# A change to a kernel

A Trainium2 kernel in raw Bass. Each change is traced through the code before it is run; then its result is given, and at the end why.

## The kernel

This version passes the check below. Parts that the changes do not touch are left out, as marked.

~~~python
from contextlib import ExitStack
import concourse.bass as bass
# ... lines 3 to 8 stand in the diff
AX = mybir.AxisListType
P = 128
EPS = 1e-5
# ... lines 12 to 19 stand in the diff
    def link(self, ins):
        self.step(ins)
        self.eng.wait_ge(self.sem, self.base + self.n)
    def enter(self, i, per_pass):
        self.before, self.per = self.base + self.n, per_pass
        self.base, self.n = self.before + i * per_pass, 0
    def leave(self, passes):
        assert self.n == self.per, (self.n, self.per)
        self.base, self.n = self.before + passes * self.per, 0
# ... lines 29 to 31 left out
    for _ in range(3):
# ... lines 33 to 47 left out
def build_layers(nc, x, ctx, Wq0, bq0, Wk0, bk0, Wv0, bv0, Wo0, bo0, gate0, W10, b10, W20, b20,
                 Wq1, Wk1, Wv1, Wo1, bo1, gq1, betaq1, gk1, betak1, gate1, W11, b11, W21, b21, out):
    NB, L, D = x.shape
    S = ctx.shape[1]
    T = NB * L
    NT = T // P
    TB = L // P
    KC = D // P
    E, _, H0 = W10.shape
    H1 = W11.shape[2]
# ... lines 58 to 61 left out
    TILES0 = 2 * T // P + E
    CAP = -(-5 * T // (4 * E))
    CT = CAP // P
    TILES1 = E * CT
    assert CAP % P == 0
    xn_dram = nc.dram_tensor("xn_scratch", (T, D), F32, kind="Internal").ap()
    y0_dram = nc.dram_tensor("y0_scratch", (TILES0 * P, D), F32, kind="Internal").ap()
    xm_dram = nc.dram_tensor("xm_scratch", (T, 2 * D), F32, kind="Internal").ap()
    top = ExitStack()
    with top:
        x_sb = top.enter_context(nc.sbuf_tensor("x_sb", [P, NT, D], F32))
# ... lines 73 to 78 stand in the diff
                    xn_dram, z_all, NB, L, D, S, TB, KC, HEADS, HD0, E)
        with ExitStack() as routes:
            a1 = attention_1_weights(nc, routes, D, KC, INNER)
# ... lines 82 to 96 stand in the diff
                xn_dram, z_all, NB, L, D, S, TB, KC, HEADS, HD, E):
    HM = P // HD
    JT = -(-HM * S // P)
# ... lines 100 to 103 left out
    with ExitStack() as c:
        def sb(name, shape, dt=F32):
            return c.enter_context(nc.sbuf_tensor("a0_" + name, shape, dt))
        def sem(name):
            return c.enter_context(nc.semaphore("a0_" + name))
# ... lines 109 to 120 left out
        x0_in, dve_chain, xn_ready = sem("x0_in"), sem("dve_chain"), sem("xn_ready")
        x_in, ctx_in, w_in, b_in = (sem(n) for n in ("x_in", "ctx_in", "w_in", "b_in"))
        v_moved = [sem(f"v_moved{m}") for m in range(KC)]
        ident_ready, mask_ready, pads_ready = sem("ident_ready"), sem("mask_ready"), sem("pads_ready")
        pool_chain = sem("pool_chain")
# ... lines 126 to 139 left out
        def write(dve, i, h, rows, ready):
            for t, x_tile in enumerate(tiles(i, h)):
                k = TH * h + t
                dve.tensor_scalar(rows[:, k, :], x_tile, mv[:, k, 0:1], rstd[:, k:k + 1],
                                  ALU.subtract, ALU.mult).then_inc(ready, 1)
        with ExitStack() as c2:
            ps = c2.enter_context(nc.psum_tensor("a0_setup", [P, 8, 512], F32))
            block = c2.enter_context(nc.Block())
            @block.sync
            def _(sp):
                sp.dma_start(ctx_sb[:], ctx.rearrange("n s d -> s n d")).then_inc(ctx_in, 16)
                sp.dma_start(x4[:, 0, :, :], x[0].rearrange("(k p) d -> p k d", p=P)).then_inc(x0_in, 16)
                for w, src in ((wk, Wk), (wv, Wv), (wq, Wq), (wo, Wo)):
                    sp.dma_start(w[:], src.rearrange("(k p) n -> p k n", p=P)).then_inc(w_in, 16)
                sp.dma_start(x_sb[:, TB:NB * TB, :], x[1:NB].rearrange("n (k p) d -> p (n k) d", p=P)).then_inc(x_in, 16)
            @block.scalar
            def _(act):
                act.dma_start(bkT[:], bk.rearrange("(m p) -> p m", p=P), allow_slow_non_contiguous=True).then_inc(b_in, 16)
                act.dma_start(bqT[:], bq.rearrange("(m p) -> p m", p=P), allow_slow_non_contiguous=True).then_inc(b_in, 16)
# ... lines 159 to 164 left out
                for m in range(KC):
                    act.wait_ge(kv_done, m + 1)
                    act.activation(kT[:, m, :, :].rearrange("p n s -> p (n s)"), ps[:, 2 + m, 0:NB * S], ACT.Identity,
                                   bias=bkT[:, m:m + 1]).then_inc(k_ready, 1)
# ... lines 169 to 218 left out
        with ExitStack() as c2:
            def sb2(name, shape, dt=F32):
                return c2.enter_context(nc.sbuf_tensor("a0m_" + name, shape, dt))
            def sem2(name):
                return c2.enter_context(nc.semaphore("a0m_" + name))
            gate_sb = sb2("gate", [P, KC, E])
            xn2 = sb2("xn2", [P, TB, D])
            xT, x2T = sb2("xT", [P, KC, L]), sb2("x2T", [P, KC, L])
# ... lines 227 to 235 left out
            scores_done, max_ready, exp_done = sem2("scores_done"), sem2("max_ready"), sem2("exp_done")
# ... lines 237 to 295 left out
            def _(pe):
# ... lines 297 to 315 left out
                def turn(n, kind, u, rows, ready, i):
                    h, k = divmod(u, KC)
                    pe.wait_ge(ready, TB * i + TH * (h + 1))
                    ps = take(n, kind, u)
# ... lines 320 to 322 left out
                def project_q(n, m, h, i):
                    kind = "q0" if m == 0 else "q1"
                    pe.wait_ge(freed["xT"], 4 * i + 2 * h + 2)
                    ps = take(n, kind, h)
# ... lines 327 to 330 left out
                def output(n, w, i):
                    pe.wait_ge(o_moved, KC * i + KC)
                    ps = take(n, "out", w)
                    for t in range(2):
                        c0 = (2 * w + t) * P
# ... lines 336 to 339 left out
                def logits(n, h, i):
                    pe.wait_ge(freed["x2"], 4 * i + 2 * h + 2)
                    ps = take(n, "z", h)
# ... lines 343 to 377 left out
            def _(act):
# ... lines 379 to 393 left out
                def take_q(m, h, i):
                    kind = "q0" if m == 0 else "q1"
                    act.wait_ge(full[kind], 2 * i + h + 1)
                    act.activation(qT[:, m, h * HALF:(h + 1) * HALF], bank(kind, h), ACT.Identity,
                                   bias=bqT[:, m:m + 1]).then_inc(freed[kind], 1)
# ... lines 399 to 434 left out
            def _(dve):
# ... lines 436 to 463 left out
                def row(n):
                    for u in range(U):
# ... lines 466 to 479 left out
                        if u == 3 and has(n + 1) and has(n):
                            dve.wait_ge(chain.sem, chain.base + chain.n)
                            moments(dve, chain, stats, mv, var[:], rstd[:], tmp[:], D)
                        if 4 <= u <= 5 and has(n + 1) and has(n):
                            wait(dve, full["xT"], 4 * (n + 1))
# ... lines 485 to 494 left out
                        if u == 7 and has(n - 1):
                            dve.wait_ge(chain.sem, chain.base + chain.n)
# ... lines 497 to 504 left out
                        for h in range(2):
                            take_logits(h, n - 1)
                dve.sem_inc(freed["z"], per["z"])
# ... lines 508 to 513 stand in the diff
    r = Routes()
    def kept(name, shape, dt=F32):
        return keep.enter_context(nc.sbuf_tensor(f"{tag}_{name}", shape, dt))
    r.gates = [kept(f"gate{k}", [P, NT]) for k in range(K)]
    r.slot = [kept(f"slot{k}", [P, NT + 1], I32) for k in range(K)]
    r.token = kept("token", [P, TILES + 1], I32)
    r.expert = kept("expert", [P, TILES], I32)
    if CAP is not None:
# ... lines 522 to 534 stand in the diff
        hot_all = sb("hot_all", [P, NT, E], BF16)
        m1, m2, m3 = sb("m1", [P, NT]), sb("m2", [P, NT]), sb("m3", [P, NT])
# ... lines 537 to 549 left out
        in_row = [sb(f"in_row{k}", [P, NT, P], BF16) for k in range(K)]
        in_tile = [sb(f"in_tile{k}", [P, NT, GROUPS, TILES], BF16) for k in range(K)]
        in_tile_f = sb("in_tile_f", [P, NT, TILES], BF16)
# ... lines 553 to 561 stand in the diff
        block = c.enter_context(nc.Block())
        @block.sync
        def _(sp):
            load(sp)
        @block.gpsimd
        def _(pool):
            pool.iota(iota_e[:], [[1, E]], base=-E, channel_multiplier=0, allow_small_or_imprecise_dtypes=True)
            pool.iota(iota_p[:], [[1, P]], base=0, channel_multiplier=0, allow_small_or_imprecise_dtypes=True)
            pool.iota(iota_t[:], [[1, TILES]], base=0, channel_multiplier=0, allow_small_or_imprecise_dtypes=True)
            pool.iota(iota_i[:], [[1, NT]], base=0, channel_multiplier=0, allow_small_or_imprecise_dtypes=True)
            pool.iota(own_p[:], [[0, 1]], base=0, channel_multiplier=1, allow_small_or_imprecise_dtypes=True)
            pool.memset(ones_e[:], 1.0)
            pool.memset(r.token[:, TILES:TILES + 1], 0)
            for k in range(K):
# ... lines 576 to 588 stand in the diff
                          skip_group_check=True)
            pe.matmul(rank_ps[:, 0:NT * E], lower[:], h2, start=False, stop=True, skip_group_check=True)
# ... lines 591 to 597 stand in the diff
                                     in_tile[k][:, i, :, :].rearrange("p a t -> p (a t)"),
                                     start=(k == 0 and i == 0), stop=(k == K - 1 and i == NT - 1))
# ... lines 600 to 619 stand in the diff
            left = p
            for k in range(K):
# ... lines 622 to 629 left out
            if K == 2:
# ... lines 631 to 633 left out
                for k in range(K):
                    link(dve.tensor_tensor(r.gates[k][:], r.gates[k][:], m3[:], ALU.mult))
# ... lines 636 to 642 stand in the diff
                link(dve.tensor_scalar(count_t[:], count_i[:], P.bit_length() - 1, None, ALU.logical_shift_right))
                link(dve.tensor_copy(tiles_f[:], count_t[:]))
                link(dve.tensor_tensor_scan(upto[:], ones_e[:], tiles_f[:], 0.0, ALU.mult, ALU.add))
                link(dve.tensor_tensor(first[:], upto[:], tiles_f[:], ALU.subtract))
# ... lines 647 to 651 left out
            for k in range(K):
# ... lines 653 to 681 left out
                if CAP is not None:
                    chain.step(dve.tensor_copy(in_tile[k][:, :, 2, :], in_tile_f[:]))
                    link(dve.tensor_copy(m1[:], r.gates[k][:]))
                    for part in range(3):
                        link(dve.tensor_copy(gate_part[:], m1[:]))
                        chain.step(dve.tensor_tensor(m1[:], m1[:], gate_part[:], ALU.subtract))
                        link(dve.tensor_tensor(in_tile[k][:, :, 3 + part, :], in_tile_f[:],
                                               gate_part[:, :].rearrange("p (i a) -> p i a", a=1)
                                               .to_broadcast([P, NT, TILES]), ALU.mult))
            dve.tensor_copy(tf[:], ti[:]).then_inc(rows_ready, 1)
            link(dve.tensor_tensor(tile_e[:], upto[:, :].rearrange("p (a e) -> p a e", a=1).to_broadcast([P, TILES, E]),
                                   iota_t[:, :].rearrange("p (t a) -> p t a", a=1).to_broadcast([P, TILES, E]),
# ... lines 694 to 700 stand in the diff
            if CAP is not None:
                link(dve.tensor_scalar(token_f[:], token_ps[:, 2 * TILES:3 * TILES], -FAR, FAR, ALU.mult, ALU.add))
                chain.step(dve.tensor_tensor(r.target[:], r.token[:, 0:TILES], token_f[:], ALU.add))
                link(dve.tensor_copy(r.slot_gate[:], token_ps[:, 3 * TILES:4 * TILES]))
# ... lines 705 to 710 stand in the diff
    w = Weights()
    HC = H // P
    def kept(name, shape):
        return keep.enter_context(nc.sbuf_tensor("e0_" + name, shape, F32))
    w.w1, w.w2 = kept("w1", [P, KC, E, H]), kept("w2", [P, HC, E, D])
    w.b1_b, w.b2_b = kept("b1_b", [P, E, H]), kept("b2_b", [P, E, D])
    w.w_in = keep.enter_context(nc.semaphore("e0_w_in"))
    w.loads = KC + HC + 2
    return w
def load_experts_0(sp, w, W1, b1, W2, b2, E, D, H, KC, a1, Wk1):
    for k in range(KC):
        sp.dma_start(w.w1[:, k, :, :], W1[:, k * P:(k + 1) * P, :].rearrange("e p h -> p e h")).then_inc(w.w_in, 16)
    sp.dma_start(w.b1_b[:, :, :].rearrange("p e h -> p (e h)"),
                 b1.rearrange("(a e) h -> a (e h)", a=1).to_broadcast([P, E * H])).then_inc(w.w_in, 16)
    for j in range(H // P):
        sp.dma_start(w.w2[:, j, :, :], W2[:, j * P:(j + 1) * P, :].rearrange("e p d -> p e d")).then_inc(w.w_in, 16)
    sp.dma_start(w.b2_b[:, :, :].rearrange("p e h -> p (e h)"),
                 b2.rearrange("(a e) h -> a (e h)", a=1).to_broadcast([P, E * D])).then_inc(w.w_in, 16)
    sp.dma_start(a1.wk[:], Wk1.rearrange("(k p) n -> p k n", p=P)).then_inc(a1.wk_in, 16)
def attention_1_weights(nc, keep, D, KC, INNER):
    w = Weights()
    def kept(name, shape):
        return keep.enter_context(nc.sbuf_tensor("a1_" + name, shape, F32))
    w.wq, w.wk, w.wv = (kept(n, [P, KC, INNER]) for n in ("wq", "wk", "wv"))
    w.wo = kept("wo", [P, INNER // P, D])
    w.wk_in, w.w_in = (keep.enter_context(nc.semaphore("a1_" + n)) for n in ("wk_in", "w_in"))
# ... lines 737 to 743 left out
def experts_0(nc, xn_dram, y_dram, ident, r, w, E, D, H, KC, TILES, a1, Wq1, Wv1, Wo1, HD1):
    HC = H // P
    w1, w2, b1_b, b2_b = w.w1, w.w2, w.b1_b, w.b2_b
    with ExitStack() as c:
        def sb(name, shape, dt=F32):
            return c.enter_context(nc.sbuf_tensor("e0_" + name, shape, dt))
        def sem(name):
            return c.enter_context(nc.semaphore("e0_" + name))
        index = sb("index", [P, 2], I32)
        xg = sb("xg", [P, 2, D])
        xT = sb("xT", [P, 2, KC * P])
        h_sb = sb("h", [P, 2, H])
        hT = sb("hT", [P, 2, H])
        y_sb = sb("y", [P, 2, D])
        means = sb("means", [P, a1.wq.shape[1] * a1.wq.shape[2] // HD1])
        index_ready, dve_chain = sem("index_ready"), sem("dve_chain")
        gathered = [sem(f"gathered{b}") for b in range(2)]
        stored = [sem(f"stored{b}") for b in range(2)]
        x_turned, xT_ready, h_done, h_ready, h_turned, hT_ready, y_done, y_ready = (
            sem(s) for s in ("x_turned", "xT_ready", "h_done", "h_ready", "h_turned", "hT_ready", "y_done", "y_ready"))
        x_ps = c.enter_context(nc.psum_tensor("e0_x_ps", [P, 2, 512], F32))
        h_ps = c.enter_context(nc.psum_tensor("e0_h_ps", [P, 2, 512], F32))
        hT_ps = c.enter_context(nc.psum_tensor("e0_hT_ps", [P, 2, 512], F32))
        y_ps = c.enter_context(nc.psum_tensor("e0_y_ps", [P, 2, 512], F32))
# ... lines 768 to 775 left out
        def later(i):
            return not isinstance(i, int) or i > 0
        def has_next(i):
            return not isinstance(i, int) or i + 1 < PAIRS
# ... lines 780 to 808 left out
        def _(pe):
            def turn_x(i, b):
                pe.wait_ge(gathered[b], 16 * i + 16)
                if later(i):
                    pe.wait_ge(xT_ready, 2 * i + b - 1)
                for k in range(KC):
                    last = pe.transpose(x_ps[:, b, k * P:(k + 1) * P], xg[:, b, k * P:(k + 1) * P], ident[:])
                last.then_inc(x_turned, 1)
# ... lines 817 to 847 left out
        def _(act):
            def take_x(i, b):
                act.wait_ge(x_turned, 2 * i + b + 1)
                if later(i):
                    act.wait_ge(h_done, 2 * i + b - 1)
                act.copy(xT[:, b, :], x_ps[:, b, 0:KC * P]).then_inc(xT_ready, 1)
# ... lines 854 to 886 left out
def attention_1(nc, passed, a1, bo, gq, betaq, gk, betak, gate, x_sb, ident, ctxT, y0_dram, r0, z_all,
# ... lines 888 to 913 left out
    with ExitStack() as c:
        def sb(name, shape, dt=F32):
            return c.enter_context(nc.sbuf_tensor("a1_" + name, shape, dt))
        def sem(name):
            return c.enter_context(nc.semaphore("a1_" + name))
# ... lines 919 to 924 left out
        b_in = sem("b_in")
        setup_chain, dve_chain = sem("setup_chain"), sem("dve_chain")
        with ExitStack() as c2:
            def sb2(name, shape, dt=F32):
                return c2.enter_context(nc.sbuf_tensor("a1s_" + name, shape, dt))
            def sem2(name):
                return c2.enter_context(nc.semaphore("a1s_" + name))
# ... lines 932 to 941 left out
            k_ps = c2.enter_context(nc.psum_tensor("a1s_k_ps", [P, 2, 512], F32))
# ... lines 943 to 948 left out
            def _(sp):
# ... lines 950 to 959 left out
                for h, s0, n, j, p0 in pieces:
                    at = v_at[j] + (h - first_head[j]) * HD
# ... lines 962 to 1009 left out
            def _(act):
                for n in range(NB):
                    for h in range(2):
# ... lines 1013 to 1015 left out
                        ps = k_ps[0:S, h, :].rearrange("s (h d) -> s h d", d=HD)
# ... lines 1017 to 1050 left out
        with ExitStack() as c2:
            def sb3(name, shape, dt=F32):
                return c2.enter_context(nc.sbuf_tensor("a1m_" + name, shape, dt))
            def sem3(name):
                return c2.enter_context(nc.semaphore("a1m_" + name))
            YR = 4
# ... lines 1057 to 1062 left out
            xT, x2T = sb3("xT", [P, KC * P]), sb3("x2T", [P, 2, KC * P])
# ... lines 1064 to 1081 left out
            gathered = [sem3(f"gathered{b}") for b in range(YR)]
# ... lines 1083 to 1175 left out
            def _(pe):
                def turn(n, k, kind, u, rows, count):
# ... lines 1178 to 1182 left out
                def turn_x(n, k, t):
                    wait(pe, xn_ready, n, t)
                    turn(n, k, "xT", 0, xn[:, t % 2, :], KC)
# ... lines 1186 to 1205 left out
                def values(n, k, t):
# ... lines 1207 to 1209 left out
                    for j in range(JT):
                        h = first_head[j]
                        while h <= last_head[j]:
                            b = h // OH
                            h1 = min(last_head[j], b * OH + OH - 1)
                            at = v_at[j] + (h - first_head[j]) * HD
# ... lines 1216 to 1271 left out
            def _(act):
                def take_x(n, t):
                    wait(act, full["xT"], n, t)
                    act.copy(xT[:], work[:, bank_of("xT", 0), 0:KC * P]).then_inc(freed["xT"], 1)
# ... lines 1276 to 1337 left out
            def _(dve):
# ... lines 1339 to 1347 left out
                def slot(n, k):
# ... lines 1349 to 1383 left out
                    if enters or leaves or queries:
                        dve.wait_ge(chain.sem, chain.base + chain.n)
                        rsqrt(dve, chain, rstd[:], var[:], tmp[:])
                    if enters:
                        t = k + 4
                        wait(dve, full["xT"], n, t - 2)
                        dve.tensor_scalar(xn[:, t % 2, :], x_sb[:, TB * n + t, :], mv[:, 0, 0:1], rstd[:, 0:1],
                                          ALU.subtract, ALU.mult).then_inc(xn_ready, 1)
# ... lines 1392 to 1399 left out
                    if leaves:
# ... lines 1401 to 1405 left out
                        dve.tensor_scalar(xn2[:, t % 2, :], x_sb[:, TB * n + t, :], mv[:, 1, 0:1], rstd[:, 1:2],
                                          ALU.subtract, ALU.mult).then_inc(xn2_ready, 1)
# ... lines 1408 to 1432 left out
                    if has(n, k):
                        dve.wait_ge(chain.sem, chain.base + chain.n)
                        wait(dve, o_done, n, k)
                        wait(dve, full["oT"], n, k - 2, per["oT"], per["oT"])
                        dve.tensor_tensor(o_sb[:, k % 2, :].rearrange("p (h d) -> p h d", d=HD),
                                          o_ps[:, :, :].rearrange("p b (h d) -> p (b h) d", d=HD),
                                          rsum[:, :].rearrange("p (h a) -> p h a", a=1).to_broadcast([P, HEADS, HD]),
# ... lines 1440 to 1458 stand in the diff
        load_expert_1(sp, w, W1, W2, b, b)
    sp.dma_start(w.b2_b[:, :, :].rearrange("p e h -> p (e h)"),
                 b2.rearrange("(a e) h -> a (e h)", a=1).to_broadcast([P, E * D])).then_inc(w.b_in, 16)
def experts_1(nc, passed, xm_dram, out, ident, r, w, W1, W2, E, D, H, KC, CT):
    HC = H // P
    CAP = CT * P
# ... lines 1465 to 1482 stand in the diff
        source_ready, target_ready = sem("source_ready"), sem("target_ready")
        b1_copied, kept = sem("b1_copied"), sem("kept")
# ... lines 1485 to 1492 stand in the diff
        block = c.enter_context(nc.Block())
# ... lines 1494 to 1510 stand in the diff
            out_rows = out.rearrange("n l d -> (n l) d")
            def gather(i, b):
                e = 2 * i + b
                if later(i):
                    pool.wait_ge(gathered[b], 16 * CT * i)
                    pool.wait_ge(x_turned, CT * (2 * i + b - 1))
                    pool.wait_ge(kept, CT * (2 * i + b - 1))
                    alone(pool, passed)
                pool.tensor_copy(source[:, b, :], r.token[:, bass.ds(CT * e, CT)]).then_inc(source_ready, 1)
                pool.wait_ge(source_ready, e + 1)
                alone(pool, passed)
                for t in range(CT):
                    pool.indirect_dma_start(xg[:, b, t, :], None, xm_dram,
                                            bass.IndirectOffsetOnAxis(ap=source[:, b, t:t + 1], axis=0)
                                            ).then_inc(gathered[b], 16)
            def scatter(i, b, first):
                e = 2 * i + b
                if not first:
                    pool.wait_ge(scattered[b], 16 * CT * i)
                    alone(pool, passed)
                pool.tensor_copy(target[:, b, :], r.target[:, bass.ds(CT * e, CT)]).then_inc(target_ready, 1)
                pool.wait_ge(target_ready, e + 1)
                for t in range(CT):
                    pool.wait_ge(y_ready, CT * e + t + 1)
# ... lines 1535 to 1547 left out
            for b in range(2):
                scatter(PASSES - 1, b, False)
            for b in range(2):
# ... lines 1551 to 1629 stand in the diff
        'L1_xattn_Wq', 'L1_xattn_Wk', 'L1_xattn_Wv', 'L1_xattn_Wo', 'L1_xattn_bo', 'L1_xattn_q_gamma',
        'L1_xattn_q_beta', 'L1_xattn_k_gamma', 'L1_xattn_k_beta', 'L1_ffn_gate_w', 'L1_ffn_w1', 'L1_ffn_b1',
# ... lines 1632 to 1644 left out
    for i, (shape, dtype) in enumerate(_OUTS):
# ... lines 1646 to 1651 left out
~~~

## The check

Each version is built for the chip and then run in the instruction-level simulator with its race detector on. The run must end, and the outputs must be finite and agree with the reference within bounds. A version can fail by a data race, a semaphore race, a deadlock, NaN or inf, wrong values, a read of memory that it has not written, or a refusal by the build. The simulator fills memory that was never written with NaN and refuses most reads of bytes that still belong to an earlier tile. The race detector takes semaphore waits and drains, with what follows from them, as order. Queue order serves between TensorE's matmuls and transposes, except in the row-tile case below; on another engine it does not order a compute instruction's write after an earlier compute instruction's read, whatever the distance. It also counts as data races, when nothing orders them, two engines on one PSUM bank and 32-partition quadrant, reads included; two matmuls from different row tiles of one tiling mode into one bank and quadrant; and two Pool instructions in which different Q7 cores both read or both write the same 16 partitions, the cores being counted from each operand's start partition. A wait on an engine's compute instruction covers its earlier compute instructions. Most reads of SBUF or PSUM bytes last written under another tensor's name are refused, padding included.

## Change 1, to the kernel above

~~~diff
--- before.py
+++ after.py
@@ -3,6 +3,7 @@
 from concourse import mybir
 F32 = mybir.dt.float32
 BF16 = mybir.dt.bfloat16
+F32R = mybir.dt.float32r
 I32 = mybir.dt.int32
 ALU = mybir.AluOpType
 ACT = mybir.ActivationFunctionType
@@ -12,8 +13,8 @@
 RSQRT_SEED = 0x5F3759DF
 FAR = 8192.0
 class Chain:
-    def __init__(self, eng, sem):
-        self.eng, self.sem, self.base, self.n = eng, sem, 0, 0
+    def __init__(self, eng, sem, base=0):
+        self.eng, self.sem, self.base, self.n = eng, sem, base, 0
     def step(self, ins):
         ins.then_inc(self.sem, 1)
         self.n += 1
@@ -73,6 +74,10 @@
         ident = top.enter_context(nc.sbuf_tensor("ident", [P, P], F32))
         ctxT = top.enter_context(nc.sbuf_tensor("ctxT", [P, KC, NB * S], F32))
         z_all = top.enter_context(nc.sbuf_tensor("z_all", [P, NT, E], F32))
+        sems = RouteSemaphores()
+        for name in ("consts_ready", "pool_chain", "exp_ready", "exp_done", "hot_ready", "ranks_done",
+                     "rows_ready", "tokens_done", "dve_chain"):
+            sems.__dict__[name] = top.enter_context(nc.semaphore("route_" + name))
         passed = top.enter_context(nc.semaphore("passed"))
         x4 = x_sb[:, :, :].rearrange("p (n k) d -> p n k d", k=TB)
         attention_0(nc, passed, x, ctx, Wq0, bq0, Wk0, bk0, Wv0, bv0, Wo0, bo0, gate0, x_sb, x4, ident, ctxT,
@@ -82,15 +87,15 @@
             r0 = routes_of(nc, "r0", routes, 2, TILES0, None, NT)
             with ExitStack() as expert_weights:
                 w0 = experts_0_weights(nc, expert_weights, E, D, H0, KC)
-                route(nc, "r0", r0, z_all, 2, E, TILES0, None, NT,
+                route(nc, sems, "r0", r0, z_all, 2, E, TILES0, None, NT,
                       lambda sp: load_experts_0(sp, w0, W10, b10, W20, b20, E, D, H0, KC, a1, Wk1))
                 experts_0(nc, xn_dram, y0_dram, ident, r0, w0, E, D, H0, KC, TILES0, a1, Wq1, Wv1, Wo1, HD1)
             attention_1(nc, passed, a1, bo1, gq1, betaq1, gk1, betak1, gate1, x_sb, ident, ctxT, y0_dram,
                         r0, z_all, xm_dram, out, NB, L, D, S, NT, KC, HEADS, HD1, INNER, E)
         with ExitStack() as routes:
             r1 = routes_of(nc, "r1", routes, 1, TILES1, CAP, NT)
-            w1 = experts_1_weights(nc, routes, E, D, H1, KC)
-            route(nc, "r1", r1, z_all, 1, E, TILES1, CAP, NT,
+            w1 = experts_1_weights(nc, routes, x_sb, E, D, H1, KC)
+            route(nc, sems, "r1", r1, z_all, 1, E, TILES1, CAP, NT,
                   lambda sp: load_experts_1(sp, w1, W11, b11, W21, b21, E, D, H1, KC))
             experts_1(nc, passed, xm_dram, out, ident, r1, w1, W11, W21, E, D, H1, KC, CT)
 def attention_0(nc, passed, x, ctx, Wq, bq, Wk, bk, Wv, bv, Wo, bo, gate, x_sb, x4, ident, ctxT,
@@ -508,6 +513,9 @@
                 program(dve, row, chain, 2 * (TB + MOMENTS_STEPS) + 2 * U)
 def alone(eng, passed):
     eng.sem_inc(passed, 1)
+class RouteSemaphores:
+    turn = 0
+    steps = 0
 class Routes:
     pass
 def routes_of(nc, tag, keep, K, TILES, CAP, NT):
@@ -522,13 +530,11 @@
         r.target = kept("target", [P, TILES], I32)
         r.slot_gate = kept("slot_gate", [P, TILES])
     return r
-def route(nc, tag, r, z, K, E, TILES, CAP, NT, load):
+def route(nc, sems, tag, r, z, K, E, TILES, CAP, NT, load):
     GROUPS = 2 if CAP is None else 6
     with ExitStack() as c:
         def sb(name, shape, dt=F32):
             return c.enter_context(nc.sbuf_tensor(f"{tag}_{name}", shape, dt))
-        def sem(name):
-            return c.enter_context(nc.semaphore(f"{tag}_{name}"))
         p, p2 = sb("p", [P, NT, E]), sb("p2", [P, NT, E])
         t1, t2 = sb("t1", [P, NT, E]), sb("t2", [P, NT, E])
         hot = [sb(f"hot{k}", [P, NT, E]) for k in range(K)]
@@ -553,9 +559,10 @@
         token_f = sb("token_f", [P, TILES])
         tile_e = sb("tile_e", [P, TILES, E], BF16)
         tile_s = sb("tile_s", [P, TILES])
-        consts_ready, pool_chain, dve_chain = sem("consts_ready"), sem("pool_chain"), sem("dve_chain")
-        exp_ready, exp_done, hot_ready, ranks_done = (sem(s) for s in ("exp_ready", "exp_done", "hot_ready", "ranks_done"))
-        rows_ready, tokens_done = sem("rows_ready"), sem("tokens_done")
+        consts_ready, pool_chain, exp_ready, exp_done = sems.consts_ready, sems.pool_chain, sems.exp_ready, sems.exp_done
+        hot_ready, ranks_done, rows_ready, tokens_done = sems.hot_ready, sems.ranks_done, sems.rows_ready, sems.tokens_done
+        sems.turn += 1
+        turn = sems.turn
         rank_ps = c.enter_context(nc.psum_tensor(f"{tag}_rank_ps", [P, 512], F32))
         count_ps = c.enter_context(nc.psum_tensor(f"{tag}_count_ps", [P, 512], F32))
         token_ps = c.enter_context(nc.psum_tensor(f"{tag}_token_ps", [P, 512], F32))
@@ -576,13 +583,13 @@
                 pool.memset(r.slot[k][:, NT:NT + 1], 0)
             pool.memset(ones[:], 1.0)
             pool.memset(lower[:], 1.0).then_inc(pool_chain, 1)
-            pool.wait_ge(pool_chain, 1)
+            pool.wait_ge(pool_chain, turn)
             pool.affine_select(out=lower[:], in_=lower[:], compare_op=ALU.is_gt, fill=0.0, base=0,
                                pattern=[[1, P]], channel_multiplier=-1).then_inc(consts_ready, 1)
         @block.tensor
         def _(pe):
-            pe.wait_ge(consts_ready, 1)
-            pe.wait_ge(hot_ready, 1)
+            pe.wait_ge(consts_ready, turn)
+            pe.wait_ge(hot_ready, turn)
             h2 = hot_all[:, :, :].rearrange("p i e -> p (i e)")
             for s in range(1, NT):
                 pe.matmul(rank_ps[:, s * E:NT * E], ones[:], h2[:, 0:(NT - s) * E], start=(s == 1), stop=False,
@@ -591,7 +598,7 @@
             for i in range(NT):
                 last = pe.matmul(count_ps[:, 0:E], ones[:], hot_all[:, i, :], start=(i == 0), stop=(i == NT - 1))
             last.then_inc(ranks_done, 1)
-            pe.wait_ge(rows_ready, 1)
+            pe.wait_ge(rows_ready, turn)
             for k in range(K):
                 for i in range(NT):
                     last = pe.matmul(token_ps[:, 0:GROUPS * TILES], in_row[k][:, i, :],
@@ -600,20 +607,20 @@
             last.then_inc(tokens_done, 1)
         @block.scalar
         def _(act):
-            act.wait_ge(exp_ready, 1)
+            act.wait_ge(exp_ready, turn)
             act.activation(t1[:], t2[:], ACT.Exp).then_inc(exp_done, 1)
         @block.vector
         def _(dve):
-            chain = Chain(dve, dve_chain)
+            chain = Chain(dve, sems.dve_chain, sems.steps)
             link = chain.link
             def per_token(a):
                 return a.rearrange("p (i a) -> p i a", a=1).to_broadcast([P, NT, E])
             def per_expert(a):
                 return a.rearrange("p (a e) -> p a e", a=1).to_broadcast([P, NT, E])
-            dve.wait_ge(consts_ready, 1)
+            dve.wait_ge(consts_ready, turn)
             link(dve.tensor_reduce(m1[:], z[:], AX.X, ALU.max))
             dve.tensor_tensor(t2[:], z[:], per_token(m1[:]), ALU.subtract).then_inc(exp_ready, 1)
-            dve.wait_ge(exp_done, 1)
+            dve.wait_ge(exp_done, turn)
             link(dve.tensor_reduce(m2[:], t1[:], AX.X, ALU.add))
             link(dve.reciprocal(m3[:], m2[:]))
             link(dve.tensor_tensor(p[:], t1[:], per_token(m3[:]), ALU.mult))
@@ -636,7 +643,7 @@
                 dve.tensor_tensor(hot_all[:], hot[0][:], hot[1][:], ALU.add).then_inc(hot_ready, 1)
             else:
                 dve.tensor_copy(hot_all[:], hot[0][:]).then_inc(hot_ready, 1)
-            dve.wait_ge(ranks_done, 1)
+            dve.wait_ge(ranks_done, turn)
             ranks = rank_ps[:, 0:NT * E].rearrange("p (i e) -> p i e", e=E)
             if CAP is None:
                 link(dve.tensor_scalar(count_i[:], count_ps[:, 0:E], float(P - 1), None, ALU.add))
@@ -694,7 +701,7 @@
                                    ALU.is_le))
             link(dve.tensor_reduce(tile_s[:], tile_e[:], AX.X, ALU.add))
             link(dve.tensor_scalar(r.expert[:], tile_s[:], float(E - 1), None, ALU.min))
-            dve.wait_ge(tokens_done, 1)
+            dve.wait_ge(tokens_done, turn)
             link(dve.tensor_copy(token_f[:], token_ps[:, TILES:2 * TILES]))
             link(dve.scalar_tensor_tensor(r.token[:, 0:TILES], token_ps[:, 0:TILES], float(P), token_f[:],
                                           ALU.mult, ALU.add))
@@ -705,6 +712,7 @@
                 for part in (4, 5):
                     link(dve.tensor_tensor(r.slot_gate[:], r.slot_gate[:],
                                            token_ps[:, part * TILES:(part + 1) * TILES], ALU.add))
+            sems.steps = chain.base + chain.n
 class Weights:
     pass
 def experts_0_weights(nc, keep, E, D, H, KC):
@@ -1440,19 +1448,24 @@
                                           ALU.mult).then_inc(o_taken, 1)
                 SLOT = (K0 - 1) + 2 + 7 + 2 + RSQRT_STEPS + 1 + 1 + 1 + 1
                 program(dve, slot, chain, TB * SLOT)
-def experts_1_weights(nc, keep, E, D, H, KC):
+def experts_1_weights(nc, keep, x_sb, E, D, H, KC):
     w = Weights()
     HC = H // P
+    SIZE = KC * H + HC * D
+    space = x_sb[:, :, :].rearrange("p t d -> p (t d)")
+    assert 2 * SIZE <= space.shape[1]
     def kept(name, shape):
         return keep.enter_context(nc.sbuf_tensor("e1_" + name, shape, F32))
-    w.w1, w.w2 = kept("w1", [P, 2, KC, H]), kept("w2", [P, 2, HC, D])
+    w.raw = [space[:, b * SIZE:(b + 1) * SIZE] for b in range(2)]
+    w.w1 = [w.raw[b][:, 0:KC * H].rearrange("p (k h) -> p k h", k=KC) for b in range(2)]
+    w.w2 = [w.raw[b][:, KC * H:SIZE].rearrange("p (j d) -> p j d", j=HC) for b in range(2)]
     w.b1_rows, w.b2_b = kept("b1_rows", [E * HC, P]), kept("b2_b", [P, E, D])
     w.b_in = keep.enter_context(nc.semaphore("e1_b_in"))
     w.w_in = [keep.enter_context(nc.semaphore(f"e1_w_in{b}")) for b in range(2)]
     return w
 def load_expert_1(sp, w, W1, W2, e, b):
-    sp.dma_start(w.w1[:, b, :, :], W1.rearrange("e (k p) h -> e p k h", p=P)[e]).then_inc(w.w_in[b], 16)
-    sp.dma_start(w.w2[:, b, :, :], W2.rearrange("e (j p) d -> e p j d", p=P)[e]).then_inc(w.w_in[b], 16)
+    sp.dma_start(w.w1[b], W1.rearrange("e (k p) h -> e p k h", p=P)[e]).then_inc(w.w_in[b], 16)
+    sp.dma_start(w.w2[b], W2.rearrange("e (j p) d -> e p j d", p=P)[e]).then_inc(w.w_in[b], 16)
 def load_experts_1(sp, w, W1, b1, W2, b2, E, D, H, KC):
     sp.dma_start(w.b1_rows[:], b1.rearrange("e (j p) -> (e j) p", p=P)).then_inc(w.b_in, 16)
     for b in range(2):
@@ -1465,18 +1478,23 @@
     HALVES = [(0, CAP // 2), (CAP // 2, CAP)]
     PASSES = E // 2
     HU = 2 * HC
+    SIZE = KC * H + HC * D
+    CHUNKS = 4
+    CHUNK = SIZE // CHUNKS
     with ExitStack() as c:
         def sb(name, shape, dt=F32):
             return c.enter_context(nc.sbuf_tensor("e1_" + name, shape, dt))
         def sem(name):
             return c.enter_context(nc.semaphore("e1_" + name))
-        w1, w2, b1_rows, b2_b = w.w1, w.w2, w.b1_rows, w.b2_b
+        b1_rows, b2_b = w.b1_rows, w.b2_b
+        w_hi, w_lo = sb("w_hi", [P, 2, SIZE], F32R), sb("w_lo", [P, 2, SIZE], F32R)
         b1T, b1_now = sb("b1T", [P, E, HC]), sb("b1_now", [P, 2, HC])
         source, target = sb("source", [P, 2, CT], I32), sb("target", [P, 2, CT], I32)
         xg = sb("xg", [P, 2, CT, 2 * D])
         x_kept = sb("x_kept", [P, 2, CT, D])
-        xT = sb("xT", [P, KC, CAP])
-        hT = sb("hT", [P, HC, CAP])
+        xT_hi, xT_lo = sb("xT_hi", [P, KC, CAP], F32R), sb("xT_lo", [P, KC, CAP], F32R)
+        h_sb = sb("h", [P, 4, CAP // 2])
+        hT_hi, hT_lo = sb("hT_hi", [P, HC, CAP], F32R), sb("hT_lo", [P, HC, CAP], F32R)
         biased = sb("biased", [P, 2, D])
         y_sb = sb("y", [P, 2, CT, D])
         b1_turned, b1_ready = sem("b1_turned"), sem("b1_ready")
@@ -1485,8 +1503,10 @@
         w_in = w.w_in
         gathered = [sem(f"gathered{b}") for b in range(2)]
         scattered = [sem(f"scattered{b}") for b in range(2)]
-        x_turned, xT_ready, h_done, h_ready, y_done, y_taken, y_ready = (
-            sem(s) for s in ("x_turned", "xT_ready", "h_done", "h_ready", "y_done", "y_taken", "y_ready"))
+        x_turned, xT_hi_ready, xT_lo_ready, w_hi_ready, w_lo_ready = (
+            sem(s) for s in ("x_turned", "xT_hi_ready", "xT_lo_ready", "w_hi_ready", "w_lo_ready"))
+        h_done, h_ready, hT_hi_ready, hT_lo_ready, y_done, y_taken, y_ready = (
+            sem(s) for s in ("h_done", "h_ready", "hT_hi_ready", "hT_lo_ready", "y_done", "y_taken", "y_ready"))
         x_ps = c.enter_context(nc.psum_tensor("e1_x_ps", [P, 2, 512], F32))
         h_ps = c.enter_context(nc.psum_tensor("e1_h_ps", [P, 4, 512], F32))
         y_ps = c.enter_context(nc.psum_tensor("e1_y_ps", [P, 2, 512], F32))
@@ -1494,17 +1514,23 @@
         def experts(eng, one):
             for b in range(2):
                 one(0, b)
-            with eng.Fori(1, PASSES) as i:
+            with eng.Fori(1, PASSES - 1) as i:
                 for b in range(2):
                     one(i, b)
+            for b in range(2):
+                one(PASSES - 1, b)
         def later(i):
             return not isinstance(i, int) or i > 0
+        def has_next(i, b):
+            return not isinstance(i, int) or 2 * i + b + 1 < E
+        def following(i, b):
+            return (i, 1) if b == 0 else (i + 1, 0)
         @block.sync
         def _(sp):
             with sp.Fori(1, PASSES) as i:
                 for b in range(2):
                     e = sp.snap(2 * i + b)
-                    sp.wait_ge(y_done, CT * (2 * i + b - 1))
+                    sp.wait_ge(w_lo_ready, CHUNKS * (2 * i + b - 1))
                     load_expert_1(sp, w, W1, W2, e, b)
         @block.gpsimd
         def _(pool):
@@ -1551,79 +1577,142 @@
                 pool.wait_ge(scattered[b], 16 * CT * PASSES)
         @block.tensor
         def _(pe):
-            pe.wait_ge(w.b_in, 32)
-            pe.transpose(x_ps[:, 0, 0:E * HC], b1_rows[:], ident[0:E * HC, 0:E * HC]).then_inc(b1_turned, 1)
-            pe.wait_ge(b1_ready, 1)
-            def one(i, b):
+            def product(ps, a_hi, a_lo, b_hi, b_lo, start, stop):
+                pe.matmul(ps, a_hi, b_hi, start=start, stop=False)
+                pe.matmul(ps, a_hi, b_lo, start=False, stop=False)
+                return pe.matmul(ps, a_lo, b_hi, start=False, stop=stop)
+            def turn_x(i, b):
                 e = 2 * i + b
+                pe.wait_ge(gathered[b], 16 * (CT * i + CT))
                 for t in range(CT):
                     if later(i) or b or t >= 2:
-                        pe.wait_ge(xT_ready, CT * e + max(t - 1, 0))
-                    pe.wait_ge(gathered[b], 16 * (CT * i + CT))
+                        pe.wait_ge(xT_lo_ready, CT * e + max(t - 1, 0))
                     for k in range(KC):
                         last = pe.transpose(x_ps[:, t % 2, k * P:(k + 1) * P], xg[:, b, t, k * P:(k + 1) * P], ident[:])
                     last.then_inc(x_turned, 1)
-                pe.wait_ge(xT_ready, CT * e + CT)
-                pe.wait_ge(w_in[b], 32 * i + 32)
+            def one(i, b):
+                e = 2 * i + b
+                pe.wait_ge(xT_lo_ready, CT * e + CT)
+                pe.wait_ge(w_hi_ready, CHUNKS * (e + 1))
+                pe.wait_ge(w_lo_ready, CHUNKS * (e + 1))
                 for u in range(HU):
                     j, s = divmod(u, 2)
                     if u >= 4:
                         pe.wait_ge(h_ready, HU * e + u - 3)
                     c0, c1 = HALVES[s]
                     for k in range(KC):
-                        last = pe.matmul(h_ps[:, u % 4, 0:c1 - c0], w1[:, b, k, j * P:(j + 1) * P], xT[:, k, c0:c1],
-                                         start=(k == 0), stop=(k == KC - 1))
+                        at = k * H + j * P
+                        last = product(h_ps[:, u % 4, 0:c1 - c0], w_hi[:, b, at:at + P], w_lo[:, b, at:at + P],
+                                       xT_hi[:, k, c0:c1], xT_lo[:, k, c0:c1], k == 0, k == KC - 1)
                     last.then_inc(h_done, 1)
-                pe.wait_ge(h_ready, HU * e + HU)
+                if has_next(i, b):
+                    turn_x(*following(i, b))
+                pe.wait_ge(hT_lo_ready, HU * e + HU)
                 for t in range(CT):
                     if later(i) or b or t >= 2:
                         pe.wait_ge(y_taken, CT * e + max(t - 1, 0))
                     for j in range(HC):
-                        last = pe.matmul(y_ps[:, t % 2, 0:D], hT[:, j, t * P:(t + 1) * P], w2[:, b, j, :],
-                                         start=(j == 0), stop=(j == HC - 1))
+                        at = KC * H + j * D
+                        last = product(y_ps[:, t % 2, 0:D], hT_hi[:, j, t * P:(t + 1) * P], hT_lo[:, j, t * P:(t + 1) * P],
+                                       w_hi[:, b, at:at + D], w_lo[:, b, at:at + D], j == 0, j == HC - 1)
                     last.then_inc(y_done, 1)
+            pe.wait_ge(w.b_in, 32)
+            pe.transpose(x_ps[:, 0, 0:E * HC], b1_rows[:], ident[0:E * HC, 0:E * HC]).then_inc(b1_turned, 1)
+            pe.wait_ge(b1_ready, 1)
+            turn_x(0, 0)
             experts(pe, one)
         @block.scalar
         def _(act):
-            act.wait_ge(b1_turned, 1)
-            act.copy(b1T[:, :, :].rearrange("p e j -> p (e j)"), x_ps[:, 0, 0:E * HC]).then_inc(b1_ready, 1)
-            act.wait_ge(b1_ready, 1)
+            def split(i, b):
+                act.wait_ge(w_in[b], 32 * i + 32)
+                if later(i):
+                    act.wait_ge(y_done, CT * (2 * i + b - 1))
+                for q in range(CHUNKS):
+                    act.copy(w_hi[:, b, q * CHUNK:(q + 1) * CHUNK], w.raw[b][:, q * CHUNK:(q + 1) * CHUNK]
+                             ).then_inc(w_hi_ready, 1)
+            def high_part(e, u):
+                j, s = divmod(u, 2)
+                c0, c1 = HALVES[s]
+                act.wait_ge(h_ready, HU * e + u + 1)
+                act.copy(hT_hi[:, j, c0:c1], h_sb[:, u % 4, 0:c1 - c0]).then_inc(hT_hi_ready, 1)
+            def take_x(i, b):
+                for t in range(CT):
+                    act.wait_ge(x_turned, CT * (2 * i + b) + t + 1)
+                    act.copy(xT_hi[:, :, t * P:(t + 1) * P],
+                             x_ps[:, t % 2, 0:KC * P].rearrange("p (k q) -> p k q", k=KC)).then_inc(xT_hi_ready, 1)
             def one(i, b):
                 e = 2 * i + b
                 act.copy(b1_now[:, b, :], b1T[:, e, :]).then_inc(b1_copied, 1)
-                for t in range(CT):
-                    act.wait_ge(x_turned, CT * e + t + 1)
-                    act.copy(xT[:, :, t * P:(t + 1) * P],
-                             x_ps[:, t % 2, 0:KC * P].rearrange("p (k q) -> p k q", k=KC)).then_inc(xT_ready, 1)
                 act.wait_ge(b1_copied, e + 1)
                 for u in range(HU):
                     j, s = divmod(u, 2)
                     c0, c1 = HALVES[s]
                     act.wait_ge(h_done, HU * e + u + 1)
-                    act.activation(hT[:, j, c0:c1], h_ps[:, u % 4, 0:c1 - c0], ACT.Relu,
+                    if u >= 4:
+                        act.wait_ge(hT_lo_ready, HU * e + u - 3)
+                    act.activation(h_sb[:, u % 4, 0:c1 - c0], h_ps[:, u % 4, 0:c1 - c0], ACT.Relu,
                                    bias=b1_now[:, b, j:j + 1]).then_inc(h_ready, 1)
+                    if u:
+                        high_part(e, u - 1)
+                high_part(e, HU - 1)
+                if has_next(i, b):
+                    take_x(*following(i, b))
+                    split(*following(i, b))
+            act.wait_ge(b1_turned, 1)
+            act.copy(b1T[:, :, :].rearrange("p e j -> p (e j)"), x_ps[:, 0, 0:E * HC]).then_inc(b1_ready, 1)
+            act.wait_ge(b1_ready, 1)
+            split(0, 0)
+            take_x(0, 0)
             experts(act, one)
         @block.vector
         def _(dve):
-            dve.wait_ge(w.b_in, 32)
-            def one(i, b):
+            def split(i, b, q):
                 e = 2 * i + b
+                dve.wait_ge(w_hi_ready, CHUNKS * e + q + 1)
+                at = slice(q * CHUNK, (q + 1) * CHUNK)
+                dve.tensor_tensor(w_lo[:, b, at], w.raw[b][:, at], w_hi[:, b, at].bitcast(F32), ALU.subtract
+                                  ).then_inc(w_lo_ready, 1)
+            def take_x(i, b):
+                e = 2 * i + b
+                for t in range(CT):
+                    dve.wait_ge(xT_hi_ready, CT * e + t + 1)
+                    at = slice(t * P, (t + 1) * P)
+                    dve.tensor_tensor(xT_lo[:, :, at], x_ps[:, t % 2, 0:KC * P].rearrange("p (k q) -> p k q", k=KC),
+                                      xT_hi[:, :, at].bitcast(F32), ALU.subtract).then_inc(xT_lo_ready, 1)
                 dve.wait_ge(gathered[b], 16 * (CT * i + CT))
                 if later(i):
                     dve.wait_ge(y_ready, CT * (2 * i + b - 1))
                 dve.tensor_copy(x_kept[:, b, :, :], xg[:, b, :, D:2 * D]).then_inc(kept, CT)
+            def low_part(e, u):
+                j, s = divmod(u, 2)
+                c0, c1 = HALVES[s]
+                dve.wait_ge(hT_hi_ready, HU * e + u + 1)
+                dve.tensor_tensor(hT_lo[:, j, c0:c1], h_sb[:, u % 4, 0:c1 - c0], hT_hi[:, j, c0:c1].bitcast(F32),
+                                  ALU.subtract).then_inc(hT_lo_ready, 1)
+            def one(i, b):
+                e = 2 * i + b
+                for u in range(HU):
+                    low_part(e, u)
+                if has_next(i, b):
+                    take_x(*following(i, b))
                 for t in range(CT):
                     dve.wait_ge(y_done, CT * e + t + 1)
                     dve.tensor_tensor(biased[:, (CT * b + t) % 2, :], y_ps[:, t % 2, 0:D], b2_b[:, e, :], ALU.add
                                       ).then_inc(y_taken, 1)
                     dve.wait_ge(y_taken, CT * e + t + 1)
                     if t == 0:
-                        dve.wait_ge(kept, CT * (2 * i + b + 1))
+                        dve.wait_ge(kept, CT * (e + 1))
                         if later(i):
                             dve.wait_ge(scattered[b], 16 * CT * i)
                     dve.scalar_tensor_tensor(y_sb[:, b, t, :], biased[:, (CT * b + t) % 2, :],
                                              r.slot_gate[:, bass.ds(CT * e + t, 1)], x_kept[:, b, t, :],
                                              ALU.mult, ALU.add).then_inc(y_ready, 1)
+                    if has_next(i, b) and t < CHUNKS:
+                        split(*following(i, b), t)
+            dve.wait_ge(w.b_in, 32)
+            for q in range(CHUNKS):
+                split(0, 0, q)
+            take_x(0, 0)
             experts(dve, one)
 _INS = ['x', 'ctx_1024', 'L0_xattn_Wq', 'L0_xattn_bq', 'L0_xattn_Wk', 'L0_xattn_bk', 'L0_xattn_Wv', 'L0_xattn_bv',
         'L0_xattn_Wo', 'L0_xattn_bo', 'L0_ffn_gate', 'L0_ffn_W1', 'L0_ffn_b1', 'L0_ffn_W2', 'L0_ffn_b2',
~~~

### Trace

1. Hunks in order.
 - F32R is added, and `Chain` takes a base.
 - Nine `route_` semaphores are allocated once in `top`; `route` takes `sems`, and its literal waits of 1 become `turn`. The chain starts at `sems.steps`.
 - Expert weights of layer 1 move into `x_sb` views: `raw[b]`, `w1[b]`, `w2[b]`.
 - `experts_1` gains `w_hi`, `w_lo`, `xT_hi/lo`, `h_sb` and `hT_hi/lo`, with new semaphores. PSUM stays 2+4+2 banks.
 - SP waits on `w_lo_ready`.
 - PE issues three float32r matmuls per old one, and turns the next x early. ACT makes high parts, DVE makes low parts.
 - `experts` peels the last pass.

2. Route semaphores. Each of `consts_ready`, `pool_chain`, `exp_ready`, `exp_done`, `hot_ready`, `ranks_done`, `rows_ready` and `tokens_done` rises by one per printed call. The first route waits for 1, the second for 2. `turn` is a local, so a late body sees its own value. `sems.steps = chain.base + chain.n` is stored after the last link, so route 1 starts from route 0's total. Lines 622-629, 631-633 and 653-681 are left out.

3. `x_sb` as weight space. Who wrote the bytes before `act.copy(w_hi..., w.raw[b]...)`? `load_expert_1` writes them by two DMAs per slot, 32 increments, under the name `x_sb`. The two DMAs cover `0:KC*H` and `KC*H:SIZE`, the whole slot. ACT waits `32 * i + 32`, the total of all DMAs so far on that slot, so neither can be partial. The printed reads of `x_sb` belong to attention_1's earlier block; its output DMAs are left out.

4. Slot reload. For e=2 SP waits `w_lo_ready >= 4*1`: expert 0's four chunks. For e=3 it waits 8, for e=7 it waits 24. Each low subtraction waited for its high chunk, so ACT's read is finished too. The raw slot is free.

5. Shapes. `q0`/`q1` and four turns per pass give KC=2, D=256. CAP must divide by 128 and CAP/2 must fit 512 columns; with power-of-two T and E this gives CAP=640, CT=5, halves of 320. Does DVE split every chunk? `if has_next(i, b) and t < CHUNKS` runs t=0..3 of 5, so all four are made. CT below 4 would starve PE, but CT=5 closes that.

6. `w_hi[b]` overwrite. For e=1, `later(0)` is false and the slot is fresh. For e=2 ACT waits `y_done >= 5`, all of expert 0. For e=7 it waits 30, experts 0 to 5. `w_lo` follows `w_hi_ready`. PE waits for `CHUNKS*(e+1)` on both before its first product.

7. x path. PE transposes tile t into bank t%2. ACT waits `x_turned`, copies to `xT_hi`, then DVE waits `xT_hi_ready` and reads the same bank. Can ACT and DVE share a bank? ACT's next tile is in the other bank, and tile t+2 needs `xT_lo_ready >= CT*e+t+1`, which is DVE's completion on tile t. At t=0 and 1 of a later expert the wait is CT*e, everything before, so odd CT is harmless. The b1 transpose in bank 0 is released by `b1_ready`.

8. Is `xT` overwritten while products read it? `turn_x(*following)` is issued after all h products. The Trainium skill's TensorE page states that matmuls complete in program order, so `x_turned` covers them. ACT waits on it before writing.

9. h path, HU≥8.
 - Activation u=4 waits `hT_lo_ready >= HU*e+1`, so the low part of u=0 is done. That low part waited for `hT_hi`, so ACT's own read of `h_sb[0]` is ordered as well.
 - Activation u of the next expert follows `h_done`, issued after PE saw `HU*e+HU` low parts.
 - `h_ps` for u=4 waits `h_ready` 1; for the next expert's u<4 the full low count implies every `h_ready`.
 - `hT_hi` of the next expert follows `h_done`, which covers the earlier y products. No open pair here.

10. Cycle search in expert 0. PE: h products, turn 1, wait low parts, y. ACT: activations with highs lagging by one, take 1, split 1. DVE: lows, take 1, then y tiles with splits. Activation 4 needs low 0, whose high was issued after activation 1. DVE's take of 1 needs ACT's, which needs PE's turn; none needs y of 0. DVE's split at t=0 needs ACT's split, which needs the load and no `y_done` for e=1. For e=2, `y_done >= 5` is already past. The last expert has `has_next(3, 1)`: 8<8, false with E=8. `Fori(1, PASSES-1)` plus peeled ends covers each expert once.

11. Pool. `gather` for e waits `x_turned` and `kept` at CT*(e-1), which are made for e-2 one expert early. PE now needs gather e before y of e-1. If Pool issued scatter e-1 ahead of gather e, this would lock. The interleave stands in left-out lines 1535-1547; with per-b scatter e-2 then gather e it holds. Unresolved by printed code.

12. `x_kept[b]` for e waits `y_ready >= CT*(e-1)`, all of e-2, on DVE itself. `kept` reaches CT*(e+1) before the final add of e. `biased` alternates; each `y_taken` wait covers the previous `scalar_tensor_tensor`. `y_sb` keeps its scattered wait.

13. Operands. `w_hi`, `w_lo`, xT and hT are written as float32r by ACT or DVE, so both sides of each product match; widths are 320 and 256, below one bank. `start` falls only on the first of the group and `stop` on the last. The dropped lo*lo term is small. DVE reads one PSUM input in `take_x`. The Trainium skill does not give float32r producer rules.

14. Space. H1 is not printed; `2*SIZE <= NT*D` bounds it. For T=4096, E=8, H1=1024, SIZE is 4096:
 - x_sb 32768, ident 512, z_all 1024, r1 904, b1_rows and b2_b 8704: 43912.
 - w_hi and w_lo 65536, small 400, xg 20480, x_kept 10240, xT 10240, h_sb 5120, hT 40960, biased 2048, y_sb 10240: 165264.
 - Sum 209176 plus ctxT, 8*NB*S. The SBUF page's figure is about 208 KiB, leaving about 3,600 bytes, enough for NB*S up to about 440. `pads_ready` and the head pieces point to an S that does not fill 128. With H1=512 there is ample room. It fits unless NB*S is above about 440.

15. Weighing. No printed pair is left unordered and no printed cycle appears. The riskiest access is PE's reading of `w_lo` and its rewriting two experts later, closed by `act.wait_ge(y_done, CT * (2 * i + b - 1))` through `w_hi_ready`. Residual risks are the unseen Pool interleave and tight SBUF. The forecast is a pass.

Verdict before the run: it passes the check (chance of passing: 70 in 100).

### Result

The version passed the check.

## Why change 1 passed

A near version failed with a data race:

~~~text
PsumBankConflict: PSUM bank conflict (core 0): Activation READ(e1_h_ps) and the earlier DVE READ(e1_h_ps) both use PSUM bank 2, partitions 0-31, and nothing orders them: the earlier instruction is DVE instruction #2033 and engine Activation is only synchronized with DVE instructions through #2031.
[cut]
~~~

From that version to this one (the hunks that bear on the fault; 14 others are left out):

~~~diff
--- before.py
+++ after.py
@@ -1487,5 +1494,5 @@
         x_kept = sb("x_kept", [P, 2, CT, D])
         xT_hi, xT_lo = sb("xT_hi", [P, KC, CAP], F32R), sb("xT_lo", [P, KC, CAP], F32R)
-        h_sb = sb("h", [P, 2, CAP // 2])
+        h_sb = sb("h", [P, 4, CAP // 2])
         hT_hi, hT_lo = sb("hT_hi", [P, HC, CAP], F32R), sb("hT_lo", [P, HC, CAP], F32R)
         biased = sb("biased", [P, 2, D])
@@ -1592,5 +1599,4 @@
                     j, s = divmod(u, 2)
                     if u >= 4:
-                        pe.wait_ge(hT_hi_ready, HU * e + u - 3)
                         pe.wait_ge(h_ready, HU * e + u - 3)
                     c0, c1 = HALVES[s]
@@ -1625,4 +1631,9 @@
                     act.copy(w_hi[:, b, q * CHUNK:(q + 1) * CHUNK], w.raw[b][:, q * CHUNK:(q + 1) * CHUNK]
                              ).then_inc(w_hi_ready, 1)
+            def high_part(e, u):
+                j, s = divmod(u, 2)
+                c0, c1 = HALVES[s]
+                act.wait_ge(h_ready, HU * e + u + 1)
+                act.copy(hT_hi[:, j, c0:c1], h_sb[:, u % 4, 0:c1 - c0]).then_inc(hT_hi_ready, 1)
             def take_x(i, b):
                 for t in range(CT):
@@ -1638,6 +1649,11 @@
                     c0, c1 = HALVES[s]
                     act.wait_ge(h_done, HU * e + u + 1)
-                    act.activation(hT_hi[:, j, c0:c1], h_ps[:, u % 4, 0:c1 - c0], ACT.Relu,
-                                   bias=b1_now[:, b, j:j + 1]).then_inc(hT_hi_ready, 1)
+                    if u >= 4:
+                        act.wait_ge(hT_lo_ready, HU * e + u - 3)
+                    act.activation(h_sb[:, u % 4, 0:c1 - c0], h_ps[:, u % 4, 0:c1 - c0], ACT.Relu,
+                                   bias=b1_now[:, b, j:j + 1]).then_inc(h_ready, 1)
+                    if u:
+                        high_part(e, u - 1)
+                high_part(e, HU - 1)
                 if has_next(i, b):
                     take_x(*following(i, b))
@@ -1672,21 +1688,10 @@
                 c0, c1 = HALVES[s]
                 dve.wait_ge(hT_hi_ready, HU * e + u + 1)
-                dve.wait_ge(h_ready, HU * e + u + 1)
-                dve.tensor_tensor(hT_lo[:, j, c0:c1], h_sb[:, u % 2, 0:c1 - c0], hT_hi[:, j, c0:c1].bitcast(F32),
+                dve.tensor_tensor(hT_lo[:, j, c0:c1], h_sb[:, u % 4, 0:c1 - c0], hT_hi[:, j, c0:c1].bitcast(F32),
                                   ALU.subtract).then_inc(hT_lo_ready, 1)
             def one(i, b):
                 e = 2 * i + b
-                dve.wait_ge(b1_copied, e + 1)
                 for u in range(HU):
-                    j, s = divmod(u, 2)
-                    c0, c1 = HALVES[s]
-                    dve.wait_ge(h_done, HU * e + u + 1)
-                    if u >= 2:
-                        dve.wait_ge(hT_lo_ready, HU * e + u - 1)
-                    dve.tensor_scalar(h_sb[:, u % 2, 0:c1 - c0], h_ps[:, u % 4, 0:c1 - c0], b1_now[:, b, j:j + 1], 0.0,
-                                      ALU.add, ALU.max).then_inc(h_ready, 1)
-                    if u:
-                        low_part(e, u - 1)
-                low_part(e, HU - 1)
+                    low_part(e, u)
                 if has_next(i, b):
                     take_x(*following(i, b))
~~~

The h phase is the tight place: PE fills the `h_ps` banks, and ACT and DVE both work on the values they hold. The check counts two engines on one PSUM bank and quadrant as a race when nothing orders them, reads included. The PSUM page says the same of the chip, where such reads collide and raise an error.

In the passing version only ACT reads `h_ps`, in `act.activation(h_sb[:, u % 4, 0:c1 - c0], h_ps[:, u % 4, 0:c1 - c0], ACT.Relu, ...)`. The high copy and DVE's subtraction both read `h_sb` in SBUF. PE refills a bank after `pe.wait_ge(h_ready, HU * e + u - 3)`, and `h_ready` is now ACT's own increment.

The near version read the bank twice: ACT's activation into `hT_hi`, and DVE's `tensor_scalar(h_sb[:, u % 2, ...], h_ps[:, u % 4, ...])`. Each waited for the same `h_done` count, with no wait between the two reads. The message names this: Activation READ and DVE READ of `e1_h_ps`, bank 2, the bank of u % 4 == 0. DVE instruction #2033 was involved, and Activation was synchronized only through #2031.

From u = 4 on, reuse of the four `h_sb` slots is guarded by `act.wait_ge(hT_lo_ready, HU * e + u - 3)`. That low part itself waited for the matching `hT_hi_ready`, so both readers are finished.

The trace in hindsight. The forecast was right. Step 9 decided most of it: it ordered the `h_sb` slots and the refill of `h_ps`. It never stated that ACT is now the only reader of `h_ps`, which is the property the near version lacked; step 7 asked the ACT/DVE bank question only for `x_ps`. The waits 8, 24, 5 and 30 and the sums 904, 43912, 165264 and 209176 recount correctly from the assumed sizes. Steps 5, 10 and 14 assumed sizes that are not printed, and step 11 left the Pool order, which stands in left-out lines, unresolved. The pass settles that the kernel fits, that Pool's order does not lock, and that the build takes the float32r operands.

To carry over. When two engines each derive a result from one PSUM bank, check for a wait between their reads, since a shared wait on the producer does not order them; evacuating by one engine into SBUF removes the pair.
